# A change to a kernel

A Trainium2 kernel in Tile for eight cores. Each change is traced through the code before it is run; then its result is given, and at the end why.

## The inputs

From the reference program:

~~~python
kernel_name = 'mk_vit_tower_cls_d1_tok_img768_r4_4b7ce9'
~~~

The reference program's inputs, by name, type and shape, before any split over the cores:

~~~text
x: bfloat16 [64, 3, 224, 224]
cls_tok: bfloat16 [1, 1, 192]
L0_tok_W_lin: bfloat16 [192, 768]
L0_tok_b_lin: bfloat16 [192]
L0_tok_cls_token: bfloat16 [1, 192]
L0_attn_w_qkv: bfloat16 [576, 192]
L0_attn_w_proj: bfloat16 [192, 192]
L0_attn_b_proj: bfloat16 [192]
L0_ffn_w_in: bfloat16 [1024, 192]
L0_ffn_g_in: bfloat16 [192]
L0_ffn_w_out: bfloat16 [192, 512]
L0_ffn_g_out: bfloat16 [512]
~~~

## The kernel

This version passes the check below. Parts that the changes do not touch are left out, as marked.

~~~python
import numpy as np
import ml_dtypes
import concourse.bass as bass
import concourse.tile as tile
from concourse import mybir
from concourse.libnrt import (
    PhysicalAddress,
    get_dma_mask_from_physical,
    logical_to_physical_core_id,
)
F32 = mybir.dt.float32
BF16 = mybir.dt.bfloat16
F16 = mybir.dt.float16
ACT = mybir.ActivationFunctionType
ALU = mybir.AluOpType
AX = mybir.AxisListType
NCORE = 8
NIMG = 8
T = 198
NTOK = NIMG * T
NT = 13
D = 192
HEADS = 12
M16 = 1536.0
LEAD = {"qkv": -0.37, "patch": 2.74, "emb": -0.19, "ffn": 2.41, "tern": 0.54}
NHS = 3
PAIR_US = 0.45
PV_US = 0.13
PE_RATE = 1500.0
def input_shard_spec():
    return {}
def _tables():
    ident = np.eye(128, dtype=np.float32)
    inv = 1.0 / 10000.0 ** (np.arange(0, 16, 2, dtype=np.float32) / 16.0)
    fr = np.arange(T, dtype=np.float32)[:, None] * inv[None, :]
    fr = np.repeat(fr, 2, axis=-1)
    blk = np.concatenate([np.cos(fr).T, np.sin(fr).T], 0)
    cs = np.tile(blk, (4, 1)).astype(np.float32)
    dup = np.zeros((128, 128), np.float32)
    for h in range(4):
        for a in range(32):
            for b in range(32):
                if a % 16 == b % 16:
                    dup[h * 32 + a, h * 32 + b] = 1.0
    sel = np.zeros((3, NTOK), np.float32)
    for i in range(NIMG):
        sel[0, i * T] = 1.0
        sel[1, i * T + 1] = 1.0
        sel[2, i * T + 2:(i + 1) * T] = 1.0
    bf = np.concatenate([ident, dup], 1).astype(ml_dtypes.bfloat16)
    return bf, sel.astype(ml_dtypes.bfloat16), ident.astype(np.float16), cs
class Flow:
    LAT = 0.2
    def __init__(self, slots):
        self.free = dict(slots)
        self.ids = list(range(slots["m"]))
        self.threads = []
        self.busy = {}
        self.now = 0.0
        self.n = 0
        self.util = {}
    def spawn(self, gen, prio, at=None):
        th = {"gen": gen, "prio": prio, "ready": self.now if at is None else at, "req": None, "done": False, "rel": (), "seq": self.n}
        self.n += 1
        self.threads.append(th)
        return th
    def _advance(self, th):
        try:
            th["req"] = th["gen"].send(th.pop("choice", None))
        except StopIteration:
            th["done"] = True
            self.threads.remove(th)
    def run(self):
        while self.threads:
            moved = True
            while moved:
                moved = False
                for th in list(self.threads):
                    if th["ready"] <= self.now:
                        if th["rel"]:
                            for k in th["rel"]:
# ... lines 82 to 85 left out
                            th["rel"] = ()
                            moved = True
                        if th["req"] is None:
                            self._advance(th)
                            moved = True
                        elif callable(th["req"]) and th["req"]():
                            th["req"] = None
# ... lines 93 to 118 left out
            later = [t["ready"] for t in self.threads if t["ready"] > self.now]
            later += [b for b in self.busy.values() if b > self.now]
            if not later:
                assert not self.threads, [(t["prio"], t["req"]) for t in self.threads][:8]
                break
            self.now = min(later)
def S_(eng, *rest):
    if not isinstance(eng, str):
        rest = (0.0,) + rest
    us, acq, rel = (rest + ((), ()))[:3]
    return (eng, us, tuple(acq), tuple(rel))
def pe(n, cols):
    return n * max(cols, 40) / PE_RATE + 0.03
def act(cols):
    return 0.06 + cols * 0.000833
def dve(cols):
    return 0.07 + cols * 0.00104
def mover(n, bf=False):
    return [("ACT", act(n)), ("DVE", dve(n // 2 if bf else n))]
def mover2(n, bf=False):
    return [("DVE", dve(n // 2 if bf else n)), ("ACT", act(n))]
def rows(t):
    return min(128, NTOK - t * 128)
def kernel(tc, ins, outs):
    nc = tc.nc
    ins = {k: v[tuple(slice(None) for _ in v.shape)] for k, v in ins.items()}
    x = ins["x"]
    out = outs[0][:, :, :].flatten_outer_dims()
# ... lines 147 to 150 left out
    cs_d = nc.inline_tensor(tcs, name="tab_cs")
    recv = nc.dram_tensor("recv_rows", [(NCORE - 1) * NTOK, D], BF16)
    PIECES = [(0, 3), (3, 6), (6, 9), (9, 11), (11, 12), (12, 13)]
    with tc.tile_pool(name="const", bufs=1) as cp, \
            tc.tile_pool(name="patch", bufs=1) as xp, \
            tc.tile_pool(name="work", bufs=2) as wp, \
            tc.tile_pool(name="ffn", bufs=3) as fp, \
            tc.tile_pool(name="small", bufs=6) as sp, \
            tc.tile_pool(name="psum", bufs=1, space=bass.MemoryType.PSUM) as pp:
        TAGS = {"s": 3, "ug": 2}
        shared = [pp.tile([128, 512], F32, name=f"shared{k}") for k in range(3)]
        def bank(dt, name, tag):
            return pp.tile([128, 2048 // mybir.dt.size(dt)], dt, tag=tag, bufs=TAGS[tag], name=name)
        def half(dt):
            k = flow.ids.pop(0)
            v = shared[k // 2][:, (k % 2) * 256:(k % 2) * 256 + 256]
            return (v if dt == F32 else v.bitcast(dt)), ("m", k)
        def copy(eng, dst, src, add=None):
            if eng == "ACT":
                if add is None:
                    nc.scalar.copy(dst, src)
                else:
                    nc.scalar.activation(dst, src, ACT.Copy, bias=add)
            elif add is None:
                nc.vector.tensor_copy(dst, src)
            else:
                nc.vector.tensor_scalar(out=dst, in0=src, scalar1=add, scalar2=None, op0=ALU.add)
        PG = [(0, 3), (3, 6), (6, 8)]
        xg = [xp.tile([(b - a) * 42, 16 * 224], BF16, name=f"xg{g}") for g, (a, b) in enumerate(PG)]
        def load_x(g, eng):
            ia, ib = PG[g]
            eng.dma_start(out=xg[g][:], in_=x[bass.ds(first + ia, ib - ia)].rearrange("n c (py pi) w -> (n c py) (pi w)", pi=16))
        tabs = cp.tile([128, 256], BF16, name="tabs")
        wl = xp.tile([96, 2, 768], BF16, name="wl")
        wq = xp.tile([96, 6, D], BF16, name="wq")
        wpj = xp.tile([96, 2, D], BF16, name="wpj")
        wi = xp.tile([128, 8, D], BF16, name="wi")
        wo = xp.tile([96, 2, 512], BF16, name="wo")
        cs = cp.tile([128, T], F32, name="cs")
        id16 = cp.tile([128, 128], F16, name="id16")
        selw = cp.tile([128, D], BF16, name="selw")
        sel = cp.tile([128, NTOK], BF16, name="sel")
        wpT = cp.tile([97, 2, D], BF16, name="wpT")
        gin_b = cp.tile([128, D], BF16, name="gin_b")
        gout_b = cp.tile([128, 512], BF16, name="gout_b")
        nc.vector.memset(selw[:], 0.0)
        nc.vector.memset(sel[:], 0.0)
        def load_x0(ih):
            nc.sync.dma_start(
                out=xg[0][:, ih * 1792:(ih + 1) * 1792],
                in_=x[bass.ds(first, 3)].rearrange("n c (py pi) w -> (n c py) (pi w)", pi=16)[:, ih * 1792:(ih + 1) * 1792],
            )
        first = nc.sync.partition_id() * NIMG
        load_x0(0)
        load_x0(1)
        nc.scalar.dma_start(out=tabs[:], in_=tb_d[:, :])
        nc.scalar.dma_start(out=wl[:], in_=ins["L0_tok_W_lin"].rearrange("(a p) f -> p a f", p=96))
        nc.scalar.dma_start(out=selw[0:1, :], in_=ins["cls_tok"].flatten_outer_dims())
        nc.scalar.dma_start(out=selw[1:2, :], in_=ins["L0_tok_cls_token"])
        nc.scalar.dma_start(out=selw[2:3, :], in_=ins["L0_tok_b_lin"].unsqueeze(0))
        nc.scalar.dma_start(out=sel[0:3, :], in_=sel_d[:, :])
        nc.sync.dma_start(out=wq[:], in_=ins["L0_attn_w_qkv"].rearrange("(a p) f -> p a f", p=96))
        nc.sync.dma_start(out=cs[:], in_=cs_d[:, :])
        load_x(1, nc.sync)
        nc.sync.dma_start(out=wi[:], in_=ins["L0_ffn_w_in"].rearrange("(a p) f -> p a f", p=128))
        nc.sync.dma_start(out=wo[:], in_=ins["L0_ffn_w_out"].rearrange("(a p) f -> p a f", p=96))
        nc.sync.dma_start(out=id16[:], in_=t16_d[:, :])
        load_x(2, nc.sync)
        nc.sync.dma_start(out=wpj[:], in_=ins["L0_attn_w_proj"].rearrange("(a p) f -> p a f", p=96))
        nc.sync.dma_start(out=wpT[96:97, 1, :], in_=ins["L0_attn_b_proj"].unsqueeze(0))
        nc.sync.dma_start(out=gin_b[:], in_=ins["L0_ffn_g_in"].unsqueeze(0).broadcast_to((128, D)))
        nc.sync.dma_start(out=gout_b[:], in_=ins["L0_ffn_g_out"].unsqueeze(0).broadcast_to((128, 512)))
        ident = tabs[:, 0:128]
        dupm = tabs[:, 128:256]
        ex = cp.tile([128, 4], F32, name="ex")
        nc.vector.memset(ex[:, 0:1], 0.5)
        nc.vector.memset(ex[:, 1:2], -0.5)
        nc.vector.memset(ex[:, 2:3], -4.0)
        ones_f = cp.tile([128, 128], F32, name="ones_f")
        nc.vector.memset(ones_f[:], 1.0)
        obuf = cp.tile([128, NT, D], BF16, name="obuf")
        r_all = cp.tile([128, NIMG, 2, HEADS, 1], F32, name="r_all")
        flag = cp.tile([1, NCORE, 8], F32, name="flag")
        mine = cp.tile([1, 8], F32, name="mine")
        nc.vector.memset(flag[:], 0.0)
        xT = cp.tile([128, 6, NTOK], BF16, name="xT")
        for i in range(NIMG):
            nc.vector.memset(xT[:, :, i * T:i * T + 2], 0.0)
        zT = cp.tile([96, 2, NTOK], BF16, name="zT")
        h_all = cp.tile([128, NT, D], F32, name="h_all")
        attnT = cp.tile([97, 2, NTOK], BF16, name="attnT")
        va = [cp.tile([99, 2, HEADS, 17], BF16, name=f"va{s}") for s in range(3)]
        wlT = cp.tile([128, 6, D], BF16, name="wlT")
        wqk = cp.tile([96, 2, 768], BF16, name="wqk")
        wv = cp.tile([96, 2, D], BF16, name="wv")
        winT = cp.tile([96, 2, 1024], BF16, name="winT")
        woutT = cp.tile([128, 4, D], BF16, name="woutT")
        wsc = {}
        SLOTS = {"s": 3, "ug": 2, "m": 6, "PT": 2, "qkv": 4, "kt": 2, "xr": 3, "ffn": 3, "emb": 4}
        flow = Flow(SLOTS)
        done = set()
        def spawn(gen, prio, at=None):
            return flow.spawn(gen, prio, at)
        def join(*ths):
            return lambda: all(t["done"] for t in ths)
        def prep_wlin():
            for hf in range(2):
                yield S_("PE", pe(6, 96), ["s"])
                ps = bank(BF16, "ps_wl", "s")
                for j in range(3):
                    for a in range(2):
                        o = (j * 2 + a) * 96
                        nc.tensor.transpose(ps[:, o:o + 96], wl[:, a, (hf * 3 + j) * 128:(hf * 3 + j + 1) * 128], ident[:96, :96])
                e = yield S_(mover(576, True), [], ["s"])
                copy(e, wlT[:, hf * 3:hf * 3 + 3, :], ps[:, 0:576].rearrange("p (j f) -> p j f", j=3))
            done.add("wl")
        def prep_wqkv():
            for kc in range(2):
                yield S_("PE", pe(6, 96), ["s"])
                ps = bank(BF16, "ps_wq", "s")
                for a in range(6):
                    nc.tensor.transpose(ps[:96, a * 96:(a + 1) * 96], wq[:, a, kc * 96:(kc + 1) * 96], ident[:96, :96])
                src = ps[:96, 0:384].rearrange("p (h d) -> p h d", d=16)
                srcp = ps[:96, 0:384].rearrange("p (h i two) -> p h i two", i=8, two=2)
                dst = wqk[:, kc, :].rearrange("p (h e) -> p h e", e=32)
                dstp = wqk[:, kc, :].rearrange("p (h e i two) -> p h e i two", e=2, i=8, two=2)
                yield S_("ACT", act(384) + act(192))
                nc.scalar.copy(dst[:, :, 0:16], src)
                nc.scalar.activation(dstp[:, :, 1, :, 0], srcp[:, :, :, 1], ACT.Copy, scale=-1.0)
                yield S_("ACT", 2 * act(192), [], ["s"])
                nc.scalar.copy(dstp[:, :, 1, :, 1], srcp[:, :, :, 0])
                nc.scalar.copy(wv[:, kc, :], ps[:96, 384:576])
            done.add("wqkv")
        def prep_wproj():
            yield S_("PE", pe(4, 96), ["m"])
            ps, mk = half(BF16)
            for kc in range(2):
                for a in range(2):
                    o = kc * D + a * 96
                    nc.tensor.transpose(ps[:96, o:o + 96], wpj[:, a, kc * 96:(kc + 1) * 96], ident[:96, :96])
            e = yield S_(mover(384, True), [], [mk])
            copy(e, wpT[:96, :, :], ps[:96, 0:2 * D].rearrange("p (k f) -> p k f", k=2))
            done.add("wp")
        def prep_tern(name, w, P, nfree, total):
            n = nfree[0] * nfree[1]
            red = cp.tile([P, 1], F32, name="red" + name)
            junk = xp.tile([P] + nfree, BF16, name="junk" + name)
            yield S_("ACT", act(n) + 0.15)
            nc.scalar.activation(junk[:], w[:], ACT.Abs, accum_out=red[:])
            yield S_("PE", 0.3, ["m"])
            sm, mk = half(F32)
            nc.tensor.matmul(sm[:, 0:1], lhsT=ones_f[:P, :], rhs=red[:], start=True, stop=True)
            sd = cp.tile([128, 1], F32, name="sd" + name)
            sc = cp.tile([128, 1], F32, name="sc" + name)
            ws = cp.tile([128, 1], F32, name="ws" + name)
            yield S_("DVE", 0.3, [], [mk])
            nc.vector.tensor_scalar(out=sd[:], in0=sm[:, 0:1], scalar1=1.0 / total, scalar2=1e-5, op0=ALU.mult, op1=ALU.max)
            nc.vector.reciprocal(sc[:], sd[:])
            nc.vector.tensor_scalar(out=ws[:], in0=sd[:], scalar1=1e-5, scalar2=None, op0=ALU.mult)
            wsc[name] = ws
            q16 = xp.tile([P] + nfree, F16, name="q16" + name)
            yield S_("Pool", 0.2 + n / 960.0)
            nc.gpsimd.tensor_scalar(out=q16[:], in0=w[:], scalar1=sc[:P], scalar2=M16, op0=ALU.mult, op1=ALU.add)
            yield S_("DVE", 0.1 + n / 3800.0)
            nc.vector.tensor_scalar(out=q16[:], in0=q16[:], scalar1=M16 - 1.0, scalar2=M16 + 1.0, op0=ALU.max, op1=ALU.min)
            if name == "i":
                for kc in range(2):
                    for hf in range(2):
                        yield S_("PE", pe(4, 128), ["m"])
                        ps, mk = half(F16)
                        for a in range(4):
                            nc.tensor.transpose(ps[:96, a * 128:(a + 1) * 128], q16[:, hf * 4 + a, kc * 96:(kc + 1) * 96], id16[:])
                        e = yield S_(mover2(512, True), [], [mk])
                        copy(e, winT[:, kc, hf * 512:(hf + 1) * 512], ps[:96, :], -M16)
            else:
# ... lines 326 to 336 left out
        def patch_part(g, ih, ni=None):
            ia = PG[g][0]
            ni = ni or PG[g][1] - ia
            P = ni * 42
            eng = yield S_([("DVE", 0.55)] + ([("Pool", 1.65)] if g else []), ["xr"])
            xr = xp.tile([P, 14, 128], BF16, name="xr", tag="xr", bufs=3)
            (nc.gpsimd if eng == "Pool" else nc.vector).tensor_copy(
                xr[:].rearrange("p px (pi pj) -> p pi px pj", pj=16),
                xg[g][:P, ih * 1792:(ih + 1) * 1792].rearrange("p (pi px pj) -> p pi px pj", pi=8, px=14),
            )
            for ph in range(2):
                yield S_("PE", pe(7, P), ["ug"], ["xr"] if ph else [])
                ps = bank(BF16, "ps_x", "ug")
                for k in range(7):
                    nc.tensor.transpose(ps[:, k * P:(k + 1) * P], xr[:, ph * 7 + k, :], ident[:P, :P])
                pv = ps[:, 0:7 * P].rearrange("p (k n c y) -> p k n c y", k=7, n=ni, c=3)
                def evac(n, eng):
                    t0 = (ia + n) * T + 2
                    dst = xT[:, :, t0:t0 + 196].rearrange("p (c i) (y q) -> p c i q y", i=2, y=14)
                    d = dst[:, :, ih, ph * 7:ph * 7 + 7, :]
                    s = pv[:, :, n, :, :].rearrange("p k c y -> p c k y")
                    if eng == "ACT":
                        nc.scalar.copy(d, s)
                    else:
                        nc.vector.tensor_copy(d, s)
                def evac_th(n):
                    e = yield S_([("ACT", 0.3), ("DVE", 0.37)])
                    evac(n, e)
                ths = [spawn(evac_th(n), PRIO["patch", g], flow.now + pe(7, P) + 0.2) for n in range(ni)]
                yield join(*ths)
                yield S_("none", 0.0, [], ["ug"])
            done.add(("patch", g, ih))
        def embed_tile(t):
            r = rows(t)
            t0 = t * 128
            need = [("patch", g, ih) for g in range(3) for ih in range(2) if PG[g][0] * T < t0 + r and PG[g][1] * T > t0]
            yield lambda: "wl" in done and all(k in done for k in need)
            yield S_("PE", pe(7, 192), ["m", "emb"])
            ps, mk = half(F32)
            nc.tensor.matmul(ps[:r, :D], lhsT=sel[:, t0:t0 + r], rhs=selw[:], start=True, stop=False)
            for j in range(6):
                nc.tensor.matmul(ps[:r, :D], lhsT=xT[:, j, t0:t0 + r], rhs=wlT[:, j, :], start=False, stop=(j == 5))
            h = h_all[:r, t, :]
            e = yield S_(mover(192), [], [mk])
            copy(e, h, ps[:r, :D])
            yield S_("DVE", 0.35)
            st = sp.tile([128, 6], F32, name="st1")
            nc.vector.bn_stats(st[:r], h)
            mv = sp.tile([128, 2], F32, name="mv1")
            nc.vector.bn_aggr(mv[:r], st[:r])
            yield S_("Pool", 0.7)
            u = sp.tile([128, 1], F32, name="u1")
            nc.gpsimd.tensor_scalar(out=u[:r], in0=mv[:r, 1:2], scalar1=1.0, scalar2=1e-5, op0=ALU.mult, op1=ALU.add)
            rs = sp.tile([128, 1], F32, name="rs1")
            nc.gpsimd.tensor_tensor(out=rs[:r], in0=u[:r], in1=ex[:r, 1:2], op=ALU.pow)
            yield S_("DVE", 0.29)
            z = fp.tile([128, D], BF16, name="z", bufs=4)
            nc.vector.tensor_scalar(out=z[:r], in0=h, scalar1=mv[:r, 0:1], scalar2=rs[:r], op0=ALU.subtract, op1=ALU.mult)
            yield S_("PE", pe(2, 128), ["m"])
            pt, mk = half(BF16)
            for kc in range(2):
                nc.tensor.transpose(pt[:96, kc * 128:kc * 128 + r], z[:r, kc * 96:(kc + 1) * 96], ident[:r, :r])
            e = yield S_(mover2(256, True), [], [mk, "emb"])
            copy(e, zT[:, :, t0:t0 + r], pt[:96, 0:256].rearrange("p (k q) -> p k q", k=2)[:, :, :r])
            done.add(("z", t))
        qe, ke = {}, {}
        def qkv_part(g, j):
            c0 = g * T
            q_t, k_t, kd = qkvt[g]
            yield S_("PE", pe(2, T), ["m"])
            ps, mk = half(F32)
            for kc in range(2):
                nc.tensor.matmul(ps[:, :T], lhsT=wqk[:, kc, j * 128:(j + 1) * 128], rhs=zT[:, kc, c0:c0 + T], start=(kc == 0), stop=(kc == 1))
            dst = q_t[:, j, :] if j < 3 else k_t[:, j - 3, :]
            yield S_("DVE", 0.28, [], [mk])
            nc.vector.tensor_tensor(out=dst, in0=ps[:, :T], in1=cs[:], op=ALU.mult)
            if j >= 3:
                yield S_("PE", pe(1, T), ["m"])
                ps, mk = half(F32)
                nc.tensor.matmul(ps[:, :T], lhsT=dupm, rhs=k_t[:, j - 3, :], start=True, stop=True)
                e = yield S_(mover(T), [], [mk])
                copy(e, kd[:, j - 3, :], ps[:, :T])
            yield S_("none", 0.0)
            done.add(("qk", g, j))
        qkvt = {}
        def qkv_group(g):
            need = [("z", t) for t in range(NT) if t * 128 < (g + 1) * T]
            yield lambda: "wqkv" in done and all(k in done for k in need)
            yield S_("none", 0.0, ["qkv", "kt"])
            q_t = wp.tile([128, 3, T], BF16, name="q_t", bufs=4)
            k_t = wp.tile([128, 3, T], BF16, name="k_t", bufs=2)
            kd = wp.tile([128, 3, T], BF16, name="kd", bufs=4)
            qkvt[g] = (q_t, k_t, kd)
            qe[g], ke[g] = q_t, kd
            ths = [spawn(qkv_part(g, j), PRIO["qkv", g]) for j in (3, 0, 4, 1, 5, 2)]
            yield join(*ths)
            yield S_("none", 0.0, [], ["kt"])
        def attn_image(i):
            g = i
            need = [("z", t) for t in range(NT) if t * 128 < (i + 1) * T]
            yield lambda: ("qk", g, 0) in done and ("qk", g, 3) in done
            yield S_("none", 0.0, ["PT"])
            PT = wp.tile([99, HEADS, 2, T], BF16, name="PT")
            v_ = va[i % 3]
            expd = set()
            def pair(h0, nh):
                yield lambda: ("qk", g, h0 // 4) in done and ("qk", g, 3 + h0 // 4) in done and ("qk", g, (h0 + nh - 1) // 4) in done and ("qk", g, 3 + (h0 + nh - 1) // 4) in done
                yield S_("PE", PAIR_US, ["s"] * nh, ["qkv"] if h0 + nh == HEADS else [])
                sp_ = [bank(F32, "ps_s", "s") for _ in range(nh)]
                for hf in range(2):
                    for k in range(nh):
                        h = h0 + k
                        b = 32 * (h % 4)
                        nc.tensor.matmul(
                            sp_[k][:99, hf * T:(hf + 1) * T],
                            lhsT=ke[g][b:b + 32, h // 4, hf * 99:hf * 99 + 99],
                            rhs=qe[g][b:b + 32, h // 4, :],
                            start=True, stop=True,
                        )
                for k in range(nh):
                    h = h0 + k
                    yield S_("ACT", act(396), [], ["s"])
                    nc.scalar.activation(PT[:, h, :, :], sp_[k][:99, 0:2 * T].rearrange("p (a q) -> p a q", a=2), ACT.Exp, scale=0.25)
                    spawn(mark(h), 0.0, flow.now + act(396) + 0.2)
            def mark(h):
                yield S_("none", 0.0)
                expd.add(h)
            for h in range(0, HEADS, NHS):
                spawn(pair(h, NHS), PRIO["attn", i])
            for hf in range(2):
                yield S_("PE", pe(2, 192), ["m"])
                ps, mk = half(F32)
                c0 = i * T + hf * 99
                for kc in range(2):
                    nc.tensor.matmul(ps[:99, :D], lhsT=zT[:, kc, c0:c0 + 99], rhs=wv[:, kc, :], start=(kc == 0), stop=(kc == 1))
                e = yield S_(mover(192), [], [mk])
                copy(e, v_[:, hf, :, 0:16], ps[:99, :D].rearrange("p (h d) -> p h d", d=16))
            pv = None
            for h0 in range(0, HEADS, NHS):
                yield lambda: all(h in expd for h in range(h0, h0 + NHS))
                yield S_("PE", PV_US * NHS + 0.05, ["m", "m"] if pv is None else [])
                if pv is None:
                    pv = [half(F32) for _ in range(2)]
                for h in range(h0, h0 + NHS):
                    for qt in range(2):
                        o = h * 17
                        for hf in range(2):
                            nc.tensor.matmul(pv[qt][0][:, o:o + 17], lhsT=PT[:, h, hf, qt * 70:qt * 70 + 128], rhs=v_[:, hf, h, :], start=(hf == 0), stop=(hf == 1))
            at = wp.tile([128, 2, D], BF16, name="at")
            R = r_all[:, i]
            def finish(qt):
                yield S_("DVE", 0.55, [], [pv[qt][1]])
                pvv = pv[qt][0][:, 0:204].rearrange("p (h e) -> p h e", e=17)
                nc.vector.reciprocal(R[:, qt], pvv[:, :, 16:17])
                nc.vector.tensor_tensor(out=at[:, qt, :].rearrange("p (h d) -> p h d", d=16), in0=pvv[:, :, 0:16], in1=R[:, qt].broadcast_to((128, HEADS, 16)), op=ALU.mult)
                yield S_("PE", pe(2, 128), ["m"])
                pt, mk = half(BF16)
                for kc in range(2):
                    nc.tensor.transpose(pt[:96, kc * 128:(kc + 1) * 128], at[:, qt, kc * 96:(kc + 1) * 96], ident[:])
                e = yield S_(mover2(198, True), [], [mk])
                a0 = 0 if qt == 0 else 29
                copy(e, attnT[:96, :, i * T + qt * 99:i * T + qt * 99 + 99], pt[:96, 0:256].rearrange("p (k q) -> p k q", k=2)[:, :, a0:a0 + 99])
            yield join(*[spawn(finish(qt), PRIO["attn", i], flow.now + PV_US * NHS + 0.25) for qt in range(2)])
            yield S_("none", 0.0, [], ["PT"])
            done.add(("attn", i))
        def attn_max(i):
            q_t, kd = qe[i], ke[i]
            v_ = va[0]
            for hf in range(2):
                yield S_("PE", 0.1, ["m"])
                ps, mk = half(F32)
                c0 = i * T + hf * 99
                for kc in range(2):
                    nc.tensor.matmul(ps[:99, :D], lhsT=zT[:, kc, c0:c0 + 99], rhs=wv[:, kc, :], start=(kc == 0), stop=(kc == 1))
                yield S_("ACT", 0.1, [], [mk])
                nc.scalar.copy(v_[:, hf, :, 0:16], ps[:99, :D].rearrange("p (h d) -> p h d", d=16))
            at = wp.tile([128, 2, D], BF16, name="at")
            for qt in range(2):
                for h in range(HEADS):
                    b = 32 * (h % 4)
                    yield S_("PE", 0.1, ["s"])
                    s_ps = bank(F32, "ps_s", "s")
                    nc.tensor.matmul(s_ps[:, :T], lhsT=q_t[b:b + 32, h // 4, qt * 70:qt * 70 + 128], rhs=kd[b:b + 32, h // 4, :], start=True, stop=True)
                    nmx = sp.tile([128, 1], F32, name="nmx", bufs=2)
                    den = sp.tile([128, 1], F32, name="den", bufs=2)
                    P_ = wp.tile([128, T], BF16, name="P_", bufs=1)
                    PT_ = wp.tile([99, 2, 128], BF16, name="PT_", bufs=1)
                    nc.vector.tensor_reduce(out=nmx[:], in_=s_ps[:, :T], axis=AX.X, op=ALU.max)
                    nc.vector.tensor_scalar(out=nmx[:], in0=nmx[:], scalar1=-0.25, scalar2=None, op0=ALU.mult)
                    yield S_("ACT", 0.1, [], ["s"])
                    nc.scalar.activation(P_[:], s_ps[:, :T], ACT.Exp, scale=0.25, bias=nmx[:], accum_out=den[:])
                    yield S_("PE", 0.1, ["m"])
                    pt, mk = half(BF16)
                    for hf in range(2):
                        nc.tensor.transpose(pt[:99, hf * 128:(hf + 1) * 128], P_[:, hf * 99:hf * 99 + 99], ident[:])
# ... lines 532 to 547 left out
        def ffn_tile(t):
# ... lines 549 to 559 left out
            h1 = fp.tile([128, D], F32, name="h1")
            nc.vector.tensor_tensor(out=h1[:r], in0=ps[:r, :D], in1=h_all[:r, t, :], op=ALU.add)
            st = sp.tile([128, 6], F32, name="st2")
            nc.vector.bn_stats(st[:r], h1[:r])
            mv = sp.tile([128, 2], F32, name="mv2")
            nc.vector.bn_aggr(mv[:r], st[:r])
            u = sp.tile([128, 1], F32, name="u2")
            tcc = sp.tile([128, 2], F32, name="tcc")
            def side1():
                yield S_("Pool", 0.85)
                nc.gpsimd.tensor_scalar(out=u[:r], in0=mv[:r, 1:2], scalar1=1e-10 * (1 + 1e-6), scalar2=1e-21, op0=ALU.mult, op1=ALU.add)
                nc.gpsimd.tensor_tensor(out=tcc[:r], in0=u[:r].broadcast_to((r, 2)), in1=ex[:r, 0:2], op=ALU.pow)
            s1 = spawn(side1(), prio, flow.now + 0.65 + 0.2)
            yield S_("DVE", 0.6)
            hc = fp.tile([128, D], F32, name="hc")
            nc.vector.scalar_tensor_tensor(out=hc[:r], in0=h1[:r], scalar=mv[:r, 0:1], in1=gin_b[:r], op0=ALU.subtract, op1=ALU.mult)
            A = sp.tile([128, 1], F32, name="A1")
# ... lines 577 to 579 left out
            Bs = sp.tile([128, 1], F32, name="Bs")
            nc.vector.tensor_scalar(out=Bs[:r], in0=A[:r], scalar1=tcc[:r, 0:1], scalar2=1.0 / 127.0, op0=ALU.max, op1=ALU.mult)
            rB = sp.tile([128, 1], F32, name="rB")
            nc.vector.reciprocal(rB[:r], Bs[:r])
            q1 = fp.tile([128, D], F16, name="q1")
            nc.vector.tensor_scalar(out=q1[:r], in0=hc[:r], scalar1=rB[:r], scalar2=M16, op0=ALU.mult, op1=ALU.add)
            bet = sp.tile([128, 1], F32, name="bet")
            hb = sp.tile([128, 1], F32, name="hb")
            b4 = sp.tile([128, 1], F32, name="b4")
            w2 = sp.tile([128, 1], F32, name="w2")
            def side2():
                yield S_("DVE", 0.26)
                nc.vector.tensor_scalar(out=bet[:r], in0=Bs[:r], scalar1=tcc[:r, 1:2], scalar2=wsc_i[:r], op0=ALU.mult, op1=ALU.mult)
                nc.vector.tensor_scalar(out=hb[:r], in0=bet[:r], scalar1=0.5, scalar2=None, op0=ALU.mult)
            def side3():
                yield S_("Pool", 0.7)
                nc.gpsimd.tensor_tensor(out=b4[:r], in0=bet[:r], in1=ex[:r, 2:3], op=ALU.pow)
                nc.gpsimd.tensor_scalar(out=w2[:r], in0=b4[:r], scalar1=4e-16, scalar2=1e30, op0=ALU.mult, op1=ALU.min)
# ... lines 598 to 603 left out
            q1T = fp.tile([96, 2, 128], BF16, name="q1T")
# ... lines 605 to 615 left out
            th = fp.tile([128, 512], F32, name="th")
            nc.scalar.activation(th[:r], gt[:r, :], ACT.Tanh, scale=hb[:r])
            yield S_("DVE", 1.2, [], ["ug", "ug"])
            y1 = fp.tile([128, 512], F32, name="y1")
            nc.vector.scalar_tensor_tensor(out=y1[:r], in0=th[:r], scalar=1.0, in1=gt[:r, :], op0=ALU.add, op1=ALU.mult)
            y2 = fp.tile([128, 512], F32, name="y2")
            nc.vector.tensor_tensor(out=y2[:r], in0=y1[:r], in1=up[:r, :], op=ALU.mult)
            y3 = fp.tile([128, 512], F32, name="y3")
            A2 = sp.tile([128, 1], F32, name="A2")
            def side4():
                e = yield S_([("Pool", 1.1), ("DVE", 0.6)])
                (nc.gpsimd if e == "Pool" else nc.vector).tensor_tensor(out=y3[:r], in0=y2[:r], in1=gout_b[:r], op=ALU.mult)
                yield S_("DVE", 0.6)
                nc.vector.tensor_reduce(out=A2[:r], in_=y3[:r], axis=AX.X, op=ALU.max, apply_absolute_value=True)
            s4 = spawn(side4(), prio, flow.now + 1.2 + 0.2)
            yield S_("ACT", 0.62)
            sq = fp.tile([128, 512], BF16, name="sq")
            SS = sp.tile([128, 1], F32, name="SS")
# ... lines 634 to 636 left out
            u2 = sp.tile([128, 1], F32, name="u3")
            nc.vector.tensor_scalar(out=u2[:r], in0=SS[:r], scalar1=1e-10 / 512.0, scalar2=w2[:r], op0=ALU.mult, op1=ALU.add)
            yield S_("Pool", 0.66)
            tc2 = sp.tile([128, 2], F32, name="tc2")
# ... lines 641 to 643 left out
            Bs2 = sp.tile([128, 1], F32, name="Bs2")
            nc.vector.tensor_scalar(out=Bs2[:r], in0=A2[:r], scalar1=tc2[:r, 0:1], scalar2=1.0 / 127.0, op0=ALU.max, op1=ALU.mult)
            rB2 = sp.tile([128, 1], F32, name="rB2")
            nc.vector.reciprocal(rB2[:r], Bs2[:r])
            gam = sp.tile([128, 1], F32, name="gam")
            nc.vector.tensor_scalar(out=gam[:r], in0=Bs2[:r], scalar1=tc2[:r, 1:2], scalar2=wsc_o[:r], op0=ALU.mult, op1=ALU.mult)
            e = yield S_([("Pool", 0.66), ("DVE", 0.45)])
            q2 = fp.tile([128, 512], F16, name="q2")
# ... lines 652 to 657 left out
            q2T = fp.tile([128, 4, 128], BF16, name="q2T")
# ... lines 659 to 668 left out
        def rrows(s, a, b):
            if b == NT:
                return None
            return recv_v[s * NTOK + a * 128:s * NTOK + b * 128, :].rearrange("(t p) f -> p t f", p=128)
        def splits(a, b):
            if b == NT:
                return ([(a, 12)] if a < 12 else []) + [(12, 13)]
            return [(a, b)]
        with tc.collective(replica_groups=[list(range(8))], shared_outs=[recv_v, flag[:]], sems=len(PIECES) + 1) as cc:
            def send(p):
                a, b = PIECES[p]
                for arm in tc.SwitchCoreId([mybir.EngineType.Pool]):
# ... lines 681 to 692 left out
                    else:
# ... lines 694 to 701 left out
                        for (ta, tb_) in splits(a, b):
                            if ta == 12:
                                k = rows(12)
                                dst = recv_v[base + 1536:base + 1536 + k, :]
                                src_ap = obuf[:k, 12, :]
                            else:
                                dst = recv_v[base + ta * 128:base + tb_ * 128, :].rearrange("(t p) f -> p t f", p=128)
                                src_ap = obuf[:, ta:tb_, :]
# ... lines 710 to 714 left out
            def store_piece(p):
                a, b = PIECES[p]
                e = min(b * 128, NTOK)
                for arm in tc.SwitchCoreId([mybir.EngineType.SP]):
                    if arm.logical % 8 == 0:
                        nc.sync.dma_start(
# ... lines 721 to 723 left out
                for (ta, tb_) in splits(a, b):
                    if ta == 12:
                        nc.scalar.dma_start(out=out[1536:NTOK, :], in_=obuf[:rows(12), 12, :])
                    else:
                        nc.scalar.dma_start(out=out[ta * 128:tb_ * 128, :].rearrange("(t p) f -> p t f", p=128), in_=obuf[:, ta:tb_, :])
            PRIO = {}
            for i in range(NIMG):
                PRIO["attn", i] = float(i)
                PRIO["qkv", i] = i - LEAD["qkv"]
            for g in range(3):
                PRIO["patch", g] = PG[g][0] - LEAD["patch"]
            for t in range(NT):
                PRIO["emb", t] = t * 128 // T - LEAD["emb"]
                PRIO["ffn", t] = ((t * 128 + rows(t) - 1) // T) + LEAD["ffn"]
            def misc():
                yield S_("Pool", 1.5)
                nc.gpsimd.memset(attnT[96:97, 1, :], 1.0)
                for v_ in va:
                    yield S_("Pool", 0.4)
                    nc.gpsimd.memset(v_[:], 1.0)
            def checker():
                yield lambda: all(("attn", i) in done for i in range(NIMG))
                yield S_("DVE", 0.8)
                lim = sp.tile([128, 4], F32, name="lim", bufs=1)
                rv = r_all[:].rearrange("p i a h e -> p (i a h e)")
                nc.vector.tensor_reduce(out=lim[:, 0:1], in_=rv, axis=AX.X, op=ALU.max)
                nc.vector.tensor_reduce(out=lim[:, 1:2], in_=rv, axis=AX.X, op=ALU.min)
                nc.vector.tensor_scalar(out=lim[:, 2:3], in0=lim[:, 0:1], scalar1=1e20, scalar2=None, op0=ALU.is_le)
                nc.vector.tensor_scalar(out=lim[:, 3:4], in0=lim[:, 1:2], scalar1=1e-30, scalar2=None, op0=ALU.is_ge)
                yield S_("PE", 0.2, ["m"])
                ps, mk = half(F32)
                nc.tensor.matmul(ps[0:1, 0:2], lhsT=ones_f[:, 0:1], rhs=lim[:, 2:4], start=True, stop=True)
                yield S_("DVE", 0.2, [], [mk])
                nc.vector.memset(mine[:], 0.0)
                nc.vector.tensor_scalar(out=mine[:, 0:2], in0=ps[0:1, 0:2], scalar1=-1.0, scalar2=128.0, op0=ALU.mult, op1=ALU.add)
                yield S_("none", 0.0)
                done.add("check")
            def sender(p):
                a, b = PIECES[p]
                yield lambda: all(("out", t) in done for t in range(a, b)) and (p < len(PIECES) - 1 or "check" in done)
                yield S_("Pool", 0.8)
                send(p)
                store_piece(p)
            spawn(prep_wlin(), -4.0, 5.5)
            spawn(prep_wqkv(), -2.5, 9.0)
            spawn(misc(), -5.0)
            spawn(checker(), 20.0)
            for g in range(3):
                for ih in range(2):
                    spawn(patch_part(g, ih), PRIO["patch", g], (4.2 + 1.4 * ih, 10.0, 14.5)[g])
            spawn(prep_wproj(), LEAD["tern"], 16.0)
            spawn(prep_tern("i", wi, 128, [8, D], 1024 * D), LEAD["tern"], 16.0)
            spawn(prep_tern("o", wo, 96, [2, 512], 512 * D), LEAD["tern"], 16.0)
            for t in range(NT):
                spawn(embed_tile(t), PRIO["emb", t])
            for g in range(NIMG):
                spawn(qkv_group(g), PRIO["qkv", g])
            for i in range(NIMG):
                spawn(attn_image(i), PRIO["attn", i])
            for t in range(NT):
                spawn(ffn_tile(t), PRIO["ffn", t])
            for p in range(len(PIECES)):
                spawn(sender(p), 50.0 + p)
            ET = mybir.EngineType
            with tc.manual_schedule(engines={ET.PE, ET.Activation, ET.DVE, ET.Pool}):
                flow.run()
        tot = cp.tile([1, 1], F32, name="tot")
        toti = cp.tile([1, 1], mybir.dt.int32, name="toti")
        nc.vector.tensor_tensor(out=mine[:], in0=mine[:], in1=flag[:, 1, :], op=ALU.add)
        for r in range(2, NCORE):
            nc.vector.tensor_tensor(out=mine[:], in0=mine[:], in1=flag[:, r, :], op=ALU.add)
        nc.vector.tensor_reduce(out=tot[:], in_=mine[:], axis=AX.X, op=ALU.add)
        nc.vector.tensor_copy(toti[:], tot[:])
        redo = nc.values_load(toti[:], min_val=0, max_val=2048)
        with tc.If(redo != 0):
            nc.vector.memset(attnT[:96, :, :], 0.0)
            nc.vector.memset(zT[:], 0.0)
            nc.vector.memset(xT[:], 0.0)
            with tc.For_i(0, NCORE * NIMG, 1) as img:
                nc.sync.dma_start(out=xg[0][:42, :], in_=x[bass.ds(img, 1)].rearrange("n c (py pi) w -> (n c py) (pi w)", pi=16))
                flow = Flow(SLOTS)
                done.clear()
                done.update({"wl", "wqkv", "wp", "wi", "wo", ("attn", 1)})
                def image():
                    yield join(*[flow.spawn(patch_part(0, ih, 1), 0.0) for ih in range(2)])
                    yield join(*[flow.spawn(embed_tile(t), 0.0) for t in range(2)])
                    yield join(flow.spawn(qkv_group(0), 0.0))
                    yield join(flow.spawn(attn_max(0), 0.0))
                    done.add(("attn", 0))
                    yield join(*[flow.spawn(ffn_tile(t), 0.0) for t in range(2)])
                flow.spawn(image(), 0.0)
                flow.run()
                nc.sync.dma_start(out=out[bass.ds(img * T, 128), :], in_=obuf[:, 0, :])
                nc.sync.dma_start(out=out[bass.ds(img * T + 128, T - 128), :], in_=obuf[:T - 128, 1, :])
~~~

## The check

Each version is built for the chip and then run in the instruction-level simulator with its race detector on. The run must end, and the outputs must be finite and agree with the reference within bounds. A version can fail by a data race, a semaphore race, a deadlock, NaN or inf, wrong values, a read of memory that it has not written, or a refusal by the build. The simulator fills memory that was never written with NaN and refuses most reads of bytes that still belong to an earlier tile. Tile gives a tile its slot at its first write; tiles of one tag take their slots in the order in which the code first writes them, while other ready work may be reordered; a deadlock over slots is found when the kernel is built.

## Change 1, to the kernel above

~~~diff
--- before.py
+++ after.py
@@ -47,7 +47,9 @@
         sel[0, i * T] = 1.0
         sel[1, i * T + 1] = 1.0
         sel[2, i * T + 2:(i + 1) * T] = 1.0
-    bf = np.concatenate([ident, dup], 1).astype(ml_dtypes.bfloat16)
+    r = np.arange(128)
+    bmask = ((r[:, None] // 32 == r[None, :] // 32) & (r[None, :] % 32 < 16)).astype(np.float32)
+    bf = np.concatenate([ident, dup, bmask], 1).astype(ml_dtypes.bfloat16)
     return bf, sel.astype(ml_dtypes.bfloat16), ident.astype(np.float16), cs
 class Flow:
     LAT = 0.2
@@ -157,10 +159,11 @@
             tc.tile_pool(name="ffn", bufs=3) as fp, \
             tc.tile_pool(name="small", bufs=6) as sp, \
             tc.tile_pool(name="psum", bufs=1, space=bass.MemoryType.PSUM) as pp:
-        TAGS = {"s": 3, "ug": 2}
+        TAGS = {"s": (1, 6144), "ug": (2, 2048)}
         shared = [pp.tile([128, 512], F32, name=f"shared{k}") for k in range(3)]
         def bank(dt, name, tag):
-            return pp.tile([128, 2048 // mybir.dt.size(dt)], dt, tag=tag, bufs=TAGS[tag], name=name)
+            n, size = TAGS[tag]
+            return pp.tile([128, size // mybir.dt.size(dt)], dt, tag=tag, bufs=n, name=name)
         def half(dt):
             k = flow.ids.pop(0)
             v = shared[k // 2][:, (k % 2) * 256:(k % 2) * 256 + 256]
@@ -180,7 +183,7 @@
         def load_x(g, eng):
             ia, ib = PG[g]
             eng.dma_start(out=xg[g][:], in_=x[bass.ds(first + ia, ib - ia)].rearrange("n c (py pi) w -> (n c py) (pi w)", pi=16))
-        tabs = cp.tile([128, 256], BF16, name="tabs")
+        tabs = cp.tile([128, 384], BF16, name="tabs")
         wl = xp.tile([96, 2, 768], BF16, name="wl")
         wq = xp.tile([96, 6, D], BF16, name="wq")
         wpj = xp.tile([96, 2, D], BF16, name="wpj")
@@ -222,6 +225,7 @@
         nc.sync.dma_start(out=gout_b[:], in_=ins["L0_ffn_g_out"].unsqueeze(0).broadcast_to((128, 512)))
         ident = tabs[:, 0:128]
         dupm = tabs[:, 128:256]
+        bmask = tabs[:, 256:384]
         ex = cp.tile([128, 4], F32, name="ex")
         nc.vector.memset(ex[:, 0:1], 0.5)
         nc.vector.memset(ex[:, 1:2], -0.5)
@@ -229,7 +233,8 @@
         ones_f = cp.tile([128, 128], F32, name="ones_f")
         nc.vector.memset(ones_f[:], 1.0)
         obuf = cp.tile([128, NT, D], BF16, name="obuf")
-        r_all = cp.tile([128, NIMG, 2, HEADS, 1], F32, name="r_all")
+        d_all = cp.tile([128, NIMG, 2, HEADS, 1], F32, name="d_all")
+        shift = cp.tile([128, 1], F32, name="shift")
         flag = cp.tile([1, NCORE, 8], F32, name="flag")
         mine = cp.tile([1, 8], F32, name="mine")
         nc.vector.memset(flag[:], 0.0)
@@ -246,7 +251,7 @@
         winT = cp.tile([96, 2, 1024], BF16, name="winT")
         woutT = cp.tile([128, 4, D], BF16, name="woutT")
         wsc = {}
-        SLOTS = {"s": 3, "ug": 2, "m": 6, "PT": 2, "qkv": 4, "kt": 2, "xr": 3, "ffn": 3, "emb": 4}
+        SLOTS = {"s": 1, "ug": 2, "m": 6, "PT": 2, "qkv": 4, "kt": 2, "xr": 3, "ffn": 3, "emb": 4}
         flow = Flow(SLOTS)
         done = set()
         def spawn(gen, prio, at=None):
@@ -281,6 +286,34 @@
                 nc.scalar.copy(dstp[:, :, 1, :, 1], srcp[:, :, :, 0])
                 nc.scalar.copy(wv[:, kc, :], ps[:96, 384:576])
             done.add("wqkv")
+        def prep_bound():
+            yield lambda: "wqkv" in done
+            rsum = cp.tile([128, 6], F32, name="rsum")
+            for part in range(2):
+                yield S_("PE", pe(6, 128), ["ug"])
+                ps = bank(F32, "ps_gram", "ug")
+                for j in range(3):
+                    w = wqk[:, :, (part * 3 + j) * 128:(part * 3 + j + 1) * 128]
+                    for kc in range(2):
+                        nc.tensor.matmul(ps[:, j * 128:(j + 1) * 128], lhsT=w[:, kc, :], rhs=w[:, kc, :], start=(kc == 0), stop=(kc == 1))
+                yield S_("DVE", 1.0, [], ["ug"])
+                gm = xp.tile([128, 3, 128], F32, name="gm")
+                nc.vector.tensor_tensor(out=gm[:], in0=ps[:, 0:384].rearrange("p (j c) -> p j c", j=3), in1=bmask.unsqueeze(1).broadcast_to((128, 3, 128)), op=ALU.mult)
+                nc.vector.tensor_reduce(out=rsum[:, part * 3:part * 3 + 3], in_=gm[:], axis=AX.X, op=ALU.add, apply_absolute_value=True)
+            yield S_("DVE", 0.4)
+            rmx = cp.tile([128, 2], F32, name="rmx")
+            nc.vector.tensor_reduce(out=rmx[:, 0:1], in_=rsum[:], axis=AX.X, op=ALU.max)
+            diag = xp.tile([128, 128], F32, name="diag")
+            nc.vector.tensor_scalar(out=diag[:], in0=ident, scalar1=rmx[:, 0:1], scalar2=None, op0=ALU.mult)
+            yield S_("PE", 0.5, ["m"])
+            ps, mk = half(F32)
+            nc.tensor.matmul(ps[:, 0:128], lhsT=ones_f[:], rhs=diag[:], start=True, stop=True)
+            yield S_("DVE", 0.4, [], [mk])
+            nc.vector.tensor_reduce(out=rmx[:, 1:2], in_=ps[:, 0:128], axis=AX.X, op=ALU.max)
+            nc.vector.tensor_scalar(out=shift[:], in0=rmx[:, 1:2], scalar1=-48.0 * 1.03, scalar2=75.0, op0=ALU.mult, op1=ALU.add)
+            nc.vector.tensor_scalar(out=shift[:], in0=shift[:], scalar1=0.0, scalar2=None, op0=ALU.min)
+            yield S_("none", 0.0)
+            done.add("bound")
         def prep_wproj():
             yield S_("PE", pe(4, 96), ["m"])
             ps, mk = half(BF16)
@@ -439,30 +472,30 @@
             PT = wp.tile([99, HEADS, 2, T], BF16, name="PT")
             v_ = va[i % 3]
             expd = set()
-            def pair(h0, nh):
-                yield lambda: ("qk", g, h0 // 4) in done and ("qk", g, 3 + h0 // 4) in done and ("qk", g, (h0 + nh - 1) // 4) in done and ("qk", g, 3 + (h0 + nh - 1) // 4) in done
-                yield S_("PE", PAIR_US, ["s"] * nh, ["qkv"] if h0 + nh == HEADS else [])
-                sp_ = [bank(F32, "ps_s", "s") for _ in range(nh)]
+            def scores(h0):
+                yield lambda: "bound" in done and all(("qk", g, c + a) in done for c in (h0 // 4, (h0 + 2) // 4) for a in (0, 3))
+                yield S_("PE", PAIR_US, ["s"], ["qkv"] if h0 + 3 == HEADS else [])
+                s_ps = bank(F32, "ps_s", "s")
                 for hf in range(2):
-                    for k in range(nh):
+                    for k in range(3):
                         h = h0 + k
                         b = 32 * (h % 4)
                         nc.tensor.matmul(
-                            sp_[k][:99, hf * T:(hf + 1) * T],
+                            s_ps[:99, k * 512 + hf * T:k * 512 + (hf + 1) * T],
                             lhsT=ke[g][b:b + 32, h // 4, hf * 99:hf * 99 + 99],
                             rhs=qe[g][b:b + 32, h // 4, :],
                             start=True, stop=True,
                         )
-                for k in range(nh):
-                    h = h0 + k
-                    yield S_("ACT", act(396), [], ["s"])
-                    nc.scalar.activation(PT[:, h, :, :], sp_[k][:99, 0:2 * T].rearrange("p (a q) -> p a q", a=2), ACT.Exp, scale=0.25)
-                    spawn(mark(h), 0.0, flow.now + act(396) + 0.2)
-            def mark(h):
+                yield S_("ACT", 0.15 + act(1188), [], ["s"])
+                nc.scalar.activation(
+                    PT[:, h0:h0 + 3].rearrange("p h a q -> p h (a q)"),
+                    s_ps[:99, :].rearrange("p (k c) -> p k c", k=3)[:, :, 0:2 * T],
+                    ACT.Exp, scale=0.25, bias=shift[:99, :],
+                )
                 yield S_("none", 0.0)
-                expd.add(h)
+                expd.update(range(h0, h0 + 3))
             for h in range(0, HEADS, NHS):
-                spawn(pair(h, NHS), PRIO["attn", i])
+                spawn(scores(h), PRIO["attn", i])
             for hf in range(2):
                 yield S_("PE", pe(2, 192), ["m"])
                 ps, mk = half(F32)
@@ -483,11 +516,13 @@
                         for hf in range(2):
                             nc.tensor.matmul(pv[qt][0][:, o:o + 17], lhsT=PT[:, h, hf, qt * 70:qt * 70 + 128], rhs=v_[:, hf, h, :], start=(hf == 0), stop=(hf == 1))
             at = wp.tile([128, 2, D], BF16, name="at")
-            R = r_all[:, i]
+            R = wp.tile([128, 2, HEADS, 1], F32, name="R")
+            den = d_all[:, i]
             def finish(qt):
-                yield S_("DVE", 0.55, [], [pv[qt][1]])
+                yield S_("DVE", 0.65, [], [pv[qt][1]])
                 pvv = pv[qt][0][:, 0:204].rearrange("p (h e) -> p h e", e=17)
-                nc.vector.reciprocal(R[:, qt], pvv[:, :, 16:17])
+                nc.vector.tensor_scalar(out=den[:, qt], in0=pvv[:, :, 16:17], scalar1=1e-30, scalar2=None, op0=ALU.max)
+                nc.vector.reciprocal(R[:, qt], den[:, qt])
                 nc.vector.tensor_tensor(out=at[:, qt, :].rearrange("p (h d) -> p h d", d=16), in0=pvv[:, :, 0:16], in1=R[:, qt].broadcast_to((128, HEADS, 16)), op=ALU.mult)
                 yield S_("PE", pe(2, 128), ["m"])
                 pt, mk = half(BF16)
@@ -743,19 +778,16 @@
                     nc.gpsimd.memset(v_[:], 1.0)
             def checker():
                 yield lambda: all(("attn", i) in done for i in range(NIMG))
-                yield S_("DVE", 0.8)
-                lim = sp.tile([128, 4], F32, name="lim", bufs=1)
-                rv = r_all[:].rearrange("p i a h e -> p (i a h e)")
-                nc.vector.tensor_reduce(out=lim[:, 0:1], in_=rv, axis=AX.X, op=ALU.max)
-                nc.vector.tensor_reduce(out=lim[:, 1:2], in_=rv, axis=AX.X, op=ALU.min)
-                nc.vector.tensor_scalar(out=lim[:, 2:3], in0=lim[:, 0:1], scalar1=1e20, scalar2=None, op0=ALU.is_le)
-                nc.vector.tensor_scalar(out=lim[:, 3:4], in0=lim[:, 1:2], scalar1=1e-30, scalar2=None, op0=ALU.is_ge)
+                yield S_("DVE", 0.4)
+                lim = sp.tile([128, 2], F32, name="lim", bufs=1)
+                nc.vector.tensor_reduce(out=lim[:, 0:1], in_=d_all[:].rearrange("p i a h e -> p (i a h e)"), axis=AX.X, op=ALU.min)
+                nc.vector.tensor_scalar(out=lim[:, 1:2], in0=lim[:, 0:1], scalar1=1e-25, scalar2=None, op0=ALU.is_ge)
                 yield S_("PE", 0.2, ["m"])
                 ps, mk = half(F32)
-                nc.tensor.matmul(ps[0:1, 0:2], lhsT=ones_f[:, 0:1], rhs=lim[:, 2:4], start=True, stop=True)
+                nc.tensor.matmul(ps[0:1, 0:1], lhsT=ones_f[:, 0:1], rhs=lim[:, 1:2], start=True, stop=True)
                 yield S_("DVE", 0.2, [], [mk])
                 nc.vector.memset(mine[:], 0.0)
-                nc.vector.tensor_scalar(out=mine[:, 0:2], in0=ps[0:1, 0:2], scalar1=-1.0, scalar2=128.0, op0=ALU.mult, op1=ALU.add)
+                nc.vector.tensor_scalar(out=mine[:, 0:1], in0=ps[0:1, 0:1], scalar1=-1.0, scalar2=128.0, op0=ALU.mult, op1=ALU.add)
                 yield S_("none", 0.0)
                 done.add("check")
             def sender(p):
@@ -768,6 +800,7 @@
             spawn(prep_wqkv(), -2.5, 9.0)
             spawn(misc(), -5.0)
             spawn(checker(), 20.0)
+            spawn(prep_bound(), -2.2)
             for g in range(3):
                 for ih in range(2):
                     spawn(patch_part(g, ih), PRIO["patch", g], (4.2 + 1.4 * ih, 10.0, 14.5)[g])
@@ -803,7 +836,7 @@
                 nc.sync.dma_start(out=xg[0][:42, :], in_=x[bass.ds(img, 1)].rearrange("n c (py pi) w -> (n c py) (pi w)", pi=16))
                 flow = Flow(SLOTS)
                 done.clear()
-                done.update({"wl", "wqkv", "wp", "wi", "wo", ("attn", 1)})
+                done.update({"bound", "wl", "wqkv", "wp", "wi", "wo", ("attn", 1)})
                 def image():
                     yield join(*[flow.spawn(patch_part(0, ih, 1), 0.0) for ih in range(2)])
                     yield join(*[flow.spawn(embed_tile(t), 0.0) for t in range(2)])
~~~

### Trace

1. Hunks in order.
 - `_tables`: `bmask` makes `bf` [128, 384].
 - `TAGS`: "s" becomes one tile of 6144 B; `bank` sizes by tag.
 - `tabs` widens to 384 columns, with slice 256:384 named `bmask`.
 - `r_all` gives way to `d_all` and `shift`. `SLOTS["s"]` becomes 1.
 - `prep_bound` is new: "ug" twice, "m" once, `gm`, `diag`, `rsum`, `rmx`, `shift`.
 - `pair`/`mark` become `scores`: one three-bank tile, one Exp with a bias.
 - `R` moves to `wp`; `den` goes to `d_all`, clamped.
 - `checker` tests only the minimum denominator. `prep_bound` is spawned, and "bound" is added to the redo's `done`.

2. Constant table. `tabs[:]` is loaded whole from `tb_d[:, :]`; lines 147 to 150, which make `tb_d`, are left out, but the printed tables give 128 + 128 + 128 = 384 columns. `ident` and `dupm` keep their columns. The new name `r` is not reused by the loops of `_tables`.

3. PSUM space. `shared` takes 3 banks, "s" takes 6144/2048 = 3, "ug" takes 2 × 1 = 2. The sum is 8, exactly the eight banks that the Trainium skill's PSUM page gives.

4. Other users of "s". `ps_wl` is now 3072 bf16 columns; its last transpose writes 480:576, ending at byte 1152 of its first bank. `ps_wq` is the same. In `attn_max`, `s_ps[:, :T]` ends at byte 792. No output crosses a bank.

5. Score matmuls. The destination is `k * 512 + hf * T`. For k=0: columns 0:198 and 198:396; k=1: 512:908; k=2: 1024:1420. Each lies in its own 2048-byte bank.
 Can different row tiles write one bank at once? The order is hf=0 with k=0,1,2, then hf=1 with k=0,1,2. Bank k sees only head h0+k, hence one start partition `b`: 0, 32, 64 for h0=0, and 96, 0, 32 for h0=3. The next group reuses the single slot only after the Exp has read it. The second `start=True` in a bank clears bits, not data, and neither matmul accumulates. Closed.

6. The Exp. Output `PT[:, h0:h0 + 3]` as "p h (a q)" is [99, 3, 396]; input is [99, 3, 512] cut to 0:396, the same shape. Columns 396:512, never written, are not read. One ScalarE instruction over three banks: the Trainium skill's advanced-details page allows reading several PSUM banks in one instruction, and 1188 elements lie below ScalarE's 4K PSUM limit. The bias is a [99, 1] F32 SBUF operand. Legal.

7. Is `shift` written before that read? `scores` waits for `"bound" in done`, and `done.add("bound")` follows the last write of `shift` in emission order, so the tracked dependency runs the right way. `expd.update` follows the Exp's emission, so the PV matmuls are emitted after all of PT for their heads. Removing `mark` removed only a modelled delay; semaphores come from the tile accesses. The chunk test for h0=0,3,6,9 is (0,0), (0,1), (1,2), (2,2), matching heads h0 to h0+2.

8. `prep_bound` operands. It starts after "wqkv". For part 0, j=0..2 takes columns 0:384 of `wqk`, part 1 takes 384:768. Each [96, 128] slice is both operands, giving [128, 128] at j*128, ending at column 384 of 512. Each j finishes its kc pair before the next `start`, so cleared bits hurt nothing.
 The multiply has one PSUM input and one broadcast SBUF input. `gm` [128, 3, 128] reduces to `rsum[:, part*3:part*3+3]`; both parts together fill all six columns. `gm` has one slot, but its reduce precedes the second write on VectorE. `diag` uses `rmx[:, 0:1]`, just written; the ones matmul broadcasts the maxima into 128 of a half's 256 columns. Both `rmx` columns have writers.

9. Could the new slot demands deadlock? `prep_bound` holds one "ug" at a time and releases it with its VectorE step, then takes one "m" with nothing held. It needs neither PT nor "qkv", which attention may hold while awaiting "bound". "s" is one slot, and every holder releases it with the reader that follows, taking nothing further in between. `scores` keeps the "qkv" release at h0=9. The left-out lines of `run` decide the picking, but no cycle appears.

10. `R`, two buffers. The third image first needs a PT slot, freed only after some image's `finish` pair joins. `at` has the same allocation point and a longer life, since transposes read it after `R` is done. No new wait arises that `at` does not already impose.

11. Numbers. With a layer-normed row, |z|² ≤ 192, and the masked absolute row sum G bounds each head's squared norm. Rows 16..31 of a block are signed permutations of rows 0..15, so their sums over the raw columns agree. Then 0.25·score ≤ 48G, and `-48.0 * 1.03` plus 75 holds the exponent near or below 75: exp(75) is about 4e32, and 198 terms give about 7e34, below FP32's limit. Does a loose bound underflow? At G = 2.3 the shift is about −39, so terms lie near 1e-17 and the sum stays far above 1e-25. If G were much larger, the clamp keeps `R` finite and the flag drives the redo, which subtracts its own maximum.

12. `checker`. All eight images and both qt fill `d_all`. `lim[:, 1:2]` is 1 per good partition, the matmul sums to 128, and `mine[:, 0:1]` becomes 0; the memset zeroes the rest. "check" still gates the last sender. No printed line still names `r_all` or `pair`; lines 532 to 547 of `attn_max` are left out.

13. SBUF grows by `gm` 1536 B, `diag` 512, `tabs` 256, two `R` of 96 and a few small tiles, about 2.6 KB. The full total cannot be formed with part of `ffn_tile` left out; the printed tiles come to roughly 200 KiB against about 208, so some doubt stays there.

14. Weighing. No printed line yields a fault. The riskiest new access is the three-bank Exp read with `bias=shift[:99, :]`; `"bound" in done` together with the slice `[:, :, 0:2 * T]` closes it. The remaining doubt is SBUF space and left-out lines. The forecast is a pass.

Verdict before the run: it passes the check (chance of passing: 82 in 100).

### Result

The version passed the check.

## Why change 1 passed

A near version produced NaN or inf:

~~~text
concourse.bass_interp.WorkerFailure: Worker process crashed during simulation: 1 (exit code 1), 2 (exit code 1), 3 (exit code 1), 4 (exit code 1), 5 (exit code 1), 6 (exit code 1), 7 (exit code 1), 8 (exit code 1)
Worker 1 raised bass_rust.NonfiniteError: dt.float32@ps_s_439_set:[[512, 99], [1, 396]]_acted has 7425 nonfinite elements, 18.939393939393938%
(The other workers' errors are in this exception's `raised`, and on stderr.)
~~~

From that version to this one (the hunks that bear on the fault; 10 others are left out):

~~~diff
--- before.py
+++ after.py
@@ -282,4 +287,32 @@
                 nc.scalar.copy(wv[:, kc, :], ps[:96, 384:576])
             done.add("wqkv")
+        def prep_bound():
+            yield lambda: "wqkv" in done
+            rsum = cp.tile([128, 6], F32, name="rsum")
+            for part in range(2):
+                yield S_("PE", pe(6, 128), ["ug"])
+                ps = bank(F32, "ps_gram", "ug")
+                for j in range(3):
+                    w = wqk[:, :, (part * 3 + j) * 128:(part * 3 + j + 1) * 128]
+                    for kc in range(2):
+                        nc.tensor.matmul(ps[:, j * 128:(j + 1) * 128], lhsT=w[:, kc, :], rhs=w[:, kc, :], start=(kc == 0), stop=(kc == 1))
+                yield S_("DVE", 1.0, [], ["ug"])
+                gm = xp.tile([128, 3, 128], F32, name="gm")
+                nc.vector.tensor_tensor(out=gm[:], in0=ps[:, 0:384].rearrange("p (j c) -> p j c", j=3), in1=bmask.unsqueeze(1).broadcast_to((128, 3, 128)), op=ALU.mult)
+                nc.vector.tensor_reduce(out=rsum[:, part * 3:part * 3 + 3], in_=gm[:], axis=AX.X, op=ALU.add, apply_absolute_value=True)
+            yield S_("DVE", 0.4)
+            rmx = cp.tile([128, 2], F32, name="rmx")
+            nc.vector.tensor_reduce(out=rmx[:, 0:1], in_=rsum[:], axis=AX.X, op=ALU.max)
+            diag = xp.tile([128, 128], F32, name="diag")
+            nc.vector.tensor_scalar(out=diag[:], in0=ident, scalar1=rmx[:, 0:1], scalar2=None, op0=ALU.mult)
+            yield S_("PE", 0.5, ["m"])
+            ps, mk = half(F32)
+            nc.tensor.matmul(ps[:, 0:128], lhsT=ones_f[:], rhs=diag[:], start=True, stop=True)
+            yield S_("DVE", 0.4, [], [mk])
+            nc.vector.tensor_reduce(out=rmx[:, 1:2], in_=ps[:, 0:128], axis=AX.X, op=ALU.max)
+            nc.vector.tensor_scalar(out=shift[:], in0=rmx[:, 1:2], scalar1=-48.0 * 1.03, scalar2=75.0, op0=ALU.mult, op1=ALU.add)
+            nc.vector.tensor_scalar(out=shift[:], in0=shift[:], scalar1=0.0, scalar2=None, op0=ALU.min)
+            yield S_("none", 0.0)
+            done.add("bound")
         def prep_wproj():
             yield S_("PE", pe(4, 96), ["m"])
@@ -440,28 +473,28 @@
             v_ = va[i % 3]
             expd = set()
-            def pair(h0, nh):
-                yield lambda: ("qk", g, h0 // 4) in done and ("qk", g, 3 + h0 // 4) in done and ("qk", g, (h0 + nh - 1) // 4) in done and ("qk", g, 3 + (h0 + nh - 1) // 4) in done
-                yield S_("PE", PAIR_US, ["s"] * nh, ["qkv"] if h0 + nh == HEADS else [])
-                sp_ = [bank(F32, "ps_s", "s") for _ in range(nh)]
+            def scores(h0):
+                yield lambda: "bound" in done and all(("qk", g, c + a) in done for c in (h0 // 4, (h0 + 2) // 4) for a in (0, 3))
+                yield S_("PE", PAIR_US, ["s"], ["qkv"] if h0 + 3 == HEADS else [])
+                s_ps = bank(F32, "ps_s", "s")
                 for hf in range(2):
-                    for k in range(nh):
+                    for k in range(3):
                         h = h0 + k
                         b = 32 * (h % 4)
                         nc.tensor.matmul(
-                            sp_[k][:99, hf * T:(hf + 1) * T],
+                            s_ps[:99, k * 512 + hf * T:k * 512 + (hf + 1) * T],
                             lhsT=ke[g][b:b + 32, h // 4, hf * 99:hf * 99 + 99],
                             rhs=qe[g][b:b + 32, h // 4, :],
                             start=True, stop=True,
                         )
-                for k in range(nh):
-                    h = h0 + k
-                    yield S_("ACT", act(396), [], ["s"])
-                    nc.scalar.activation(PT[:, h, :, :], sp_[k][:99, 0:2 * T].rearrange("p (a q) -> p a q", a=2), ACT.Exp, scale=25.0)
-                    spawn(mark(h), 0.0, flow.now + act(396) + 0.2)
-            def mark(h):
+                yield S_("ACT", 0.15 + act(1188), [], ["s"])
+                nc.scalar.activation(
+                    PT[:, h0:h0 + 3].rearrange("p h a q -> p h (a q)"),
+                    s_ps[:99, :].rearrange("p (k c) -> p k c", k=3)[:, :, 0:2 * T],
+                    ACT.Exp, scale=0.25, bias=shift[:99, :],
+                )
                 yield S_("none", 0.0)
-                expd.add(h)
+                expd.update(range(h0, h0 + 3))
             for h in range(0, HEADS, NHS):
-                spawn(pair(h, NHS), PRIO["attn", i])
+                spawn(scores(h), PRIO["attn", i])
             for hf in range(2):
                 yield S_("PE", pe(2, 192), ["m"])
~~~

The riskiest spot is the Exp over the raw scores, where a large argument becomes inf. The rule comes from the code and the message: every element that ScalarE's Exp writes must be finite in float32, so its argument must stay below about 88.7.

The near version ran `ACT.Exp, scale=25.0` with no bias on one bank. The message names that access, `ps_s_439_set:[[512, 99], [1, 396]]_acted`: 99 × 396 = 39204 elements, of which 7425 (18.94%) are nonfinite. At 25.0 a score above roughly 3.55 overflows; at 0.25 that score gives an exponent of only 0.89. The replacing line, `ACT.Exp, scale=0.25, bias=shift[:99, :]`, restores the factor and adds a bound.

The bound is sound. A column of `zT` (one layer-normed row) has squared norm at most 192, and G, the largest masked absolute row sum of the weights' Gram matrix, gives 0.25·score ≤ 48G. `scalar1=-48.0 * 1.03, scalar2=75.0` followed by the `min` with 0.0 keeps the exponent near or below 75.

The run shows the wrong scale, not that the shift was needed: the earlier passing kernel used 0.25 without a bias. The three-bank Exp without the bias: not run. `"bound" in done` places the Exp after the writes of `shift`.

The trace in hindsight. Step 11 decided it: it derived 48G from the norm of 192 and the factor 0.25, and its numbers recount: the shift at G = 2.3 is −38.7, exp(75) is about 3.7e32, and 198 such terms give about 7.4e34. 

G = 2.3 was an illustration, since no weight values are printed. Steps 2, 9, 12 and 13 touched left-out lines: the table's declaration, `run`, part of `attn_max` and part of `ffn_tile`. The pass settles for this build that the 384-column table loads, that no slot deadlock arises and that SBUF suffices. It does not show how much larger weights would behave, nor that the redo arm ran. The three-bank Exp passed the simulator; a chip run is not run.

To carry over. When a softmax without a per-row maximum has its Exp scale or bias changed, bound the largest argument from the norms and the scale, and check that the shifted sum neither overflows nor falls below the checker's threshold unnoticed.
